# Spiking transformer block: linear attention, squared-ReLU feed-forward, spike counts

A Trainium2 kernel in raw Bass, and a series of changes to it. Each change is traced through the code, then its result is given.

The kernel runs raw engine programs over 64 tiles of 128 rows, grouped in 16 chunks of four, in two phases. In the first phase each tile is layer-normalised, split into fp16 high and low parts, transposed by DMA, projected with Wk and passed through elu plus one; PE accumulates a per-batch matrix G in the four `acc` banks while GpSimd sums the key features, and G is copied out at each batch boundary. A short chain of matmuls then builds per-batch attention matrices from G, Wv and Wo, and the second phase pipelines the query projection, normalisation, residual, feed-forward and spike thresholds over steps 4s + t. Cross-engine hand-overs, and most same-engine dependencies, are ordered by counting semaphores, most of whose targets are derived from the tile number. Several buffers share bytes across the phases, and the PSUM tensors `proj` and `acc` are reused throughout.

## The inputs

The reference program's inputs, by name, type and shape:

~~~text
L0_attn_x: float32 [4, 2048, 256]
L0_attn_Wq: float32 [256, 1024]
L0_attn_Wk: float32 [256, 1024]
L0_attn_Wv: float32 [256, 1024]
L0_attn_Wo: float32 [1024, 256]
L0_attn_bo: float32 [256]
L0_ffn_W_fc: float32 [1024, 256]
L0_ffn_W_proj: float32 [256, 1024]
~~~

## The kernel

This version passes the check below.

~~~python
from contextlib import ExitStack
import concourse.bass as bass
import numpy as np
from concourse import mybir
ACT = mybir.ActivationFunctionType
ALU = mybir.AluOpType
AX = mybir.AxisListType
F32 = mybir.dt.float32
F16 = mybir.dt.float16
P = 128
HI, LO = 0, 1
PRODUCTS = ((HI, HI), (HI, LO), (LO, HI))
LN_EPS = 1e-5
EXP_LN_SET = 6
Z_EPS = 1e-6
QK_SCALE = 16.0
FC_SCALE = 16.0
PROJ_SCALE = 256.0
QN_SCALE = 256.0
M_SCALE = 64.0
def spike_thresholds(beta=0.9, threshold=1.0, steps=5):
    f = np.float32
    def count(y):
        mem, n = f(0), 0
        for _ in range(steps):
            reset = f(1) if mem - f(threshold) > 0 else f(0)
            mem = f(f(f(beta) * mem) + y) - reset * f(threshold)
            n += int(mem - f(threshold) > 0)
        return n
    found = []
    for k in range(1, steps + 1):
        below, above = int(f(0.0).view(np.uint32)), int(f(4.0).view(np.uint32))
        while above - below > 1:
            mid = (below + above) // 2
            if count(np.uint32(mid).view(f)) >= k:
                above = mid
            else:
                below = mid
        found.append(float(np.uint32(below).view(f)))
    return found
def at(chunk, u):
    return chunk + u // 4, u % 4
def wait_past(eng, sem, count):
    if isinstance(count, int) and count <= 0:
        return
    eng.wait_ge(sem, count)
def wait_apart(eng, sem, count, met):
    if not isinstance(count, int):
        count = eng.snap(eng.to_reg(count))
        eng.wait_ge(*met)
    wait_past(eng, sem, count)
def build(nc, x_in, Wq_in, Wk_in, Wv_in, Wo_in, bo_in, Wfc_in, Wproj_in, out):
    B, N, D = x_in.shape
    HD = Wq_in.shape[1]
    F = Wfc_in.shape[0]
    DH = 64
    H = HD // DH
    C2 = D // P
    PAIRS = HD // P
    FB = F // P
    TILES = B * N // P
    CHUNKS = TILES // 4
    BATCH_CHUNKS = CHUNKS // B
    HALF = 512
    assert (D, HD, F, N) == (256, 1024, 1024, 2048)
    THRESHOLDS = spike_thresholds()
    x_rows = x_in.rearrange("b n d -> (b n) d")
    out_rows = out.rearrange("b n d -> (b n) d")
    xT_spill = nc.dram_tensor("xT_spill", [TILES * P, 2 * D], F16).ap()
    ctx = ExitStack()
    with ctx:
        def sb(name, shape, dt):
            return ctx.enter_context(nc.sbuf_tensor(name, shape, dt))
        def sem(name):
            return ctx.enter_context(nc.semaphore(name))
        def sems(name, n):
            return [sem(f"{name}{i}") for i in range(n)]
        wq = sb("wq", [P, 2, C2, HD], F16)
        wfcT = sb("wfcT", [P, 2, FB * C2, P], F16)
        wpT = sb("wpT", [P, 2, C2 * FB, P], F16)
        m_all = sb("m_all", [P, B * 2 * PAIRS * D], F16)
        stage = m_all[:, :].bitcast(F32).rearrange("p (w n) -> p w n", w=4)
        ks_all = sb("ks_all", [P, B * HD], F32)
        wnat = ks_all[:, :].bitcast(F16).rearrange("p (w h n) -> p w h n", w=2, h=2)
        qT = sb("qT", [P, 4, 2 * PAIRS, P], F16)
        kacc = qT[:, :, :, :].rearrange("p a b c -> p (a b c)").bitcast(F32).rearrange("p (b n) -> p b n", b=B)
        h = sb("h", [P, 2, 2, FB, HALF], F16)
        gT = h[:, :, :, :, :].rearrange("p a b c d -> p (a b c d)").bitcast(F32).rearrange(
            "p (b c n) -> p b c n", b=B, c=C2)
        x2 = sb("x2", [P, 16 * D], F32)
        wo = x2[:, 8 * D:8 * D + PAIRS * D].rearrange("p (j n) -> p j n", j=PAIRS)
        wv = sb("wv", [P, C2, HD], F32)
        xn2T = sb("xn2T", [P, 2, 2 * C2, HALF], F16)
        wk = xn2T[:, :, :, :].rearrange("p a b c -> p (a b c)").rearrange("p (h c n) -> p h c n", h=2, c=C2)
        h_f = sb("h_f", [P, 4, HALF], F32)
        kvT = h_f[:, :, :].rearrange("p a b -> p (a b)").rearrange("p (r j n) -> p r j n", r=2, j=PAIRS)
        h_r = sb("h_r", [P, 2, HALF], F32)
        feat = sb("feat", [P, 2, HD], F32)
        feat16 = sb("feat16", [P, 2, 2, HD], F16)
        xnat = sb("xnat", [P, 4, 2, D], F16)
        xT = sb("xT", [P, 4, 2 * C2, P], F16)
        x_t = sb("x_t", [P, 4, D], F32)
        xn = sb("xn", [P, 2, D], F32)
        out_t = sb("out_t", [P, 4, D], F32)
        spikes = sb("spikes", [P, D], F32)
        bo_all = sb("bo_all", [P, D], F32)
        ones = sb("ones", [P, P], F32)
        ln16 = sb("ln16", [P, 1], F32)
        eps = sb("eps", [P, 1], F32)
        bn6 = sb("bn6", [P, 4, 6], F32)
        mv = sb("mv", [P, 4, 2], F32)
        logv = sb("logv", [P, 4], F32)
        seed = sb("seed", [P, 4], F32)
        newt = sb("newt", [P, 4, 3], F32)
        zsum = sb("zsum", [P, 2, H], F32)
        zeps = sb("zeps", [P, 2, H], F32)
        rz = sb("rz", [P, 2, H], F32)
        rk = sb("rk", [P, PAIRS], F32)
        rks = sb("rks", [P, B, PAIRS], F32)
        proj = ctx.enter_context(nc.psum_tensor("proj", [P, 2, HD], F32))
        acc = ctx.enter_context(nc.psum_tensor("acc", [P, 4, HALF], F32))
        consts_ready = sem("consts_ready")
        kvT_zeroed = sem("kvT_zeroed")
        w_loaded = {n: sem(f"w_loaded_{n}") for n in ("fc", "proj", "q", "v", "o", "bo")}
        wk_loaded = sems("wk_loaded", 4)
        w_hi = sem("w_hi")
        w_split = sem("w_split")
        w_turned = sems("w_turned", 4)
        xa_loaded = sems("xa_loaded", 4)
        xnT_ready = sems("xnT_ready", 4)
        xnT_spilled = sems("xnT_spilled", 4)
        k_proj, k_neg, k_exp, k_elu = sem("k_proj"), sem("k_neg"), sem("k_exp"), sem("k_elu")
        k_hi, k_lo = sem("k_hi"), sem("k_lo")
        k_added = sem("k_added")
        g_done = sem("g_done")
        g_copied = [sem("g_copied_act"), sem("g_copied_dve")]
        chain_full = sem("chain_full")
        chain_free = sem("chain_free")
        rks_ready = sem("rks_ready")
        m_hi = sem("m_hi")
        xT_loaded = sems("xT_loaded", 4)
        xb_loaded = sems("xb_loaded", 4)
        q_proj, q_neg, q_exp, q_elu = sem("q_proj"), sem("q_neg"), sem("q_exp"), sem("q_elu")
        q_ks, q_z, q_zeps, q_rz = sem("q_ks"), sem("q_z"), sem("q_zeps"), sem("q_rz")
        q_norm, q_hi, q_lo = sem("q_norm"), sem("q_hi"), sem("q_lo")
        qT_ready = sems("qT_ready", 4)
        o_done, x_biased, x2_done = sem("o_done"), sem("x_biased"), sem("x2_done")
        xn2T_ready = sems("xn2T_ready", 4)
        f1_done, h_relu, h_sq, h_hi, h_lo = (sem(n) for n in ("f1_done", "h_relu", "h_sq", "h_hi", "h_lo"))
        f2_done = sem("f2_done")
        spike_steps = sem("spike_steps")
        out_ready = sem("out_ready")
        out_stored = sems("out_stored", 4)
        class LayerNorm:
            def __init__(self, name):
                self.bn, self.stats = sem(name + "_bn"), sem(name + "_stats")
                self.log, self.seed = sem(name + "_log"), sem(name + "_seed")
                self.newton = sem(name + "_newton")
                self.norm, self.hi, self.lo = sem(name + "_norm"), sem(name + "_hi"), sem(name + "_lo")
        ln1, ln2 = LayerNorm("ln1"), LayerNorm("ln2")
        block = ctx.enter_context(nc.Block())
        def live(c, u=0):
            return not isinstance(c, int) or 0 <= 4 * c + u < TILES
        def rows(c, u):
            return bass.ds((4 * c + u) * P, P)
        def x2_at(c, u):
            return x2[:, bass.ds((c % 4) * (4 * D) + u * D, D)]
        def m_at(c, part, j):
            return m_all[:, bass.ds((c // BATCH_CHUNKS) * (2 * PAIRS * D) + (part * PAIRS + j) * D, D)]
        def ks_at(c):
            return ks_all[:, bass.ds((c // BATCH_CHUNKS) * HD, HD)]
        def drains(c):
            return isinstance(c, int) and c >= CHUNKS - 2
        def y_at(c, u):
            return acc[:, 1 - (u % 2 if drains(c) else 0), 0:D]
        def quads(eng, body):
            for b in range(B):
                first = b * BATCH_CHUNKS
                body(first, b)
                end = first + BATCH_CHUNKS - (b == B - 1)
                with eng.Fori(first + 1, end) as c:
                    body(c, None)
            body(CHUNKS - 1, None)
            body(CHUNKS, None)
        def chunks(eng, body):
            for s in range(4):
                body(s, s % 2)
            with eng.Fori(0, (CHUNKS - 4) // 2) as i:
                body(2 * i + 4, 0)
                body(2 * i + 5, 1)
            for s in range(CHUNKS, CHUNKS + 4):
                body(s, s % 2)
        def kv_jobs(b):
            return [("ksum column", b, 0)] + [("kv", b, i) for i in range(2)]
        def m_jobs(b):
            return [("m", b, i) for i in range(PAIRS // 2)]
        CHAIN = {1: [("ksum", b, i) for b in range(B) for i in range(2)], 2: kv_jobs(0) + m_jobs(0)}
        for b in range(1, B):
            CHAIN[2 * b + 1], CHAIN[2 * b + 2] = kv_jobs(b), m_jobs(b)
        JOBS = [job for part in CHAIN.values() for job in part]
        def chain_part(s, t):
            part = CHAIN.get(4 * s + t, []) if isinstance(s, int) else []
            return [(JOBS.index(job), *job) for job in part]
        def through(*job):
            return JOBS.index(job) + 1
        def chain_bank(n):
            return acc[:, 1 + n % 3, :]
        def flat(w, part):
            return w[:, part, :, :].rearrange("p c n -> p (c n)")
        SPLIT = [("k", QK_SCALE, 0, [flat(wk, part) for part in (HI, LO)]),
                 ("fc", FC_SCALE, 1, [wnat[:, 0, part, :] for part in (HI, LO)]),
                 ("proj", PROJ_SCALE, 2, [wnat[:, 1, part, :] for part in (HI, LO)]),
                 ("q", QK_SCALE, 3, [flat(wq, part) for part in (HI, LO)])]
        def split_of(b, i):
            _, scale, place, parts = SPLIT[b]
            piece = slice(i * HALF, (i + 1) * HALF)
            return 4 * b + i, stage[:, place, piece], parts[HI][:, piece], parts[LO][:, piece], scale
        @block.sync
        def _(sp):
            met = (xa_loaded[0], 16)
            def load_x(c, u, loaded):
                sp.dma_start(x_t[:, u, :], x_rows[rows(c, u), :]).then_inc(loaded[u], 16)
            def load_piece(w, i):
                blocks, half = slice(2 * i, 2 * i + 2), slice(i % 2 * HALF, (i % 2 + 1) * HALF)
                if w == "fc":
                    src = Wfc_in.rearrange("(f p) d -> p f d", p=P)[:, blocks, :]
                elif w == "o":
                    src = Wo_in.rearrange("(j p) d -> p j d", p=P)[:, blocks, :]
                else:
                    src = {"k": Wk_in, "q": Wq_in, "v": Wv_in, "proj": Wproj_in}[w][i // 2 * P:(i // 2 + 1) * P, half]
                if w == "v":
                    dst = wv[:, i // 2, half]
                elif w == "o":
                    dst = wo[:, blocks, :]
                else:
                    place = [name for name, *_ in SPLIT].index(w)
                    dst = stage[:, place, i * HALF:(i + 1) * HALF]
                    if w == "fc":
                        dst = dst.rearrange("p (f d) -> p f d", f=2)
                sp.dma_start(dst, src).then_inc(wk_loaded[i] if w == "k" else w_loaded[w], 16)
            def turn_xn(c, u):
                wait_apart(sp, ln1.lo, 4 * c + u + 1, met)
                wait_apart(sp, k_proj, 4 * c + u - 3, met)
                wait_apart(sp, xnT_spilled[u], 16 * c, met)
                sp.dma_start_transpose(xT[:, u, :, :], xnat[:, u, :, :].rearrange("p h d -> p (h d)")
                                       ).then_inc(xnT_ready[u], 16)
            def spill_xn(c, u):
                wait_apart(sp, xnT_ready[u], 16 * (c + 1), met)
                sp.dma_start(xT_spill[rows(c, u), :], xT[:, u, :, :].rearrange("p a b -> p (a b)")
                             ).then_inc(xnT_spilled[u], 16)
            def load_x_a(c, u):
                wait_apart(sp, ln1.norm, 4 * c + u - 3, met)
                load_x(c, u, xa_loaded)
            load_x(0, 0, xa_loaded)
            load_x(0, 1, xa_loaded)
            for i in range(4):
                load_piece("k", i)
            load_x(0, 2, xa_loaded)
            load_x(0, 3, xa_loaded)
            sp.wait_ge(*met)
            turn_xn(0, 0)
            for u in range(4, 6):
                load_x_a(*at(0, u))
            turn_xn(0, 1)
            spill_xn(0, 0)
            def turn_weight(w, part, dst):
                sp.wait_ge(w_split, 8 + 4 * w)
                sp.dma_start_transpose(dst[:, part, :, :], wnat[:, w, part, :]).then_inc(w_turned[2 * w + part], 16)
            def a_chunk(c, loads=(), turns=()):
                for u in range(4):
                    if live(*at(c, u + 2)):
                        turn_xn(*at(c, u + 2))
                    if live(*at(c, u + 6)):
                        load_x_a(*at(c, u + 6))
                    if live(*at(c, u + 1)):
                        spill_xn(*at(c, u + 1))
                    for w in loads:
                        load_piece(w, u)
                    if u < len(turns):
                        turn_weight(*turns[u])
            a_chunk(0)
            a_chunk(1, loads=("fc", "v"))
            with sp.Fori(2, 6) as c:
                a_chunk(c)
            a_chunk(6, loads=("proj", "o"), turns=[(0, part, wfcT) for part in (HI, LO)])
            with sp.Fori(7, 10) as c:
                a_chunk(c)
            a_chunk(10, loads=("q",), turns=[(1, part, wpT) for part in (HI, LO)])
            sp.dma_start(bo_all[:, :], bo_in.partition_broadcast(P)).then_inc(w_loaded["bo"], 16)
            with sp.Fori(11, 14) as c:
                a_chunk(c)
            a_chunk(14)
            a_chunk(15)
            def load_xT(c, u):
                wait_apart(sp, q_proj, 4 * c + u - 3, met)
                sp.dma_start(xT[:, u, :, :].rearrange("p a b -> p (a b)"), xT_spill[rows(c, u), :]
                             ).then_inc(xT_loaded[u], 16)
            def load_x_b(c, u):
                wait_apart(sp, x2_done, 4 * c + u - 3, met)
                load_x(c, u, xb_loaded)
            def turn_q(c, u):
                wait_apart(sp, q_lo, 4 * c + u + 1, met)
                wait_apart(sp, o_done, 4 * c + u - 3, met)
                sp.dma_start_transpose(qT[:, u, :, :], feat16[:, u % 2, :, :].rearrange("p h n -> p (h n)")
                                       ).then_inc(qT_ready[u], 16)
            def turn_xn2(c, u, par):
                wait_apart(sp, ln2.lo, 4 * c + u + 1, met)
                wait_apart(sp, f1_done, FB * (c - 1), met)
                sp.dma_start_transpose(xn2T[:, par, :, u * P:(u + 1) * P], xnat[:, u, :, :].rearrange("p h d -> p (h d)")
                                       ).then_inc(xn2T_ready[u], 16)
            def store_out(c, u):
                wait_apart(sp, out_ready, 4 * c + u + 1, met)
                sp.dma_start(out_rows[rows(c, u), :], out_t[:, u, :]).then_inc(out_stored[u], 16)
            for u in range(4):
                sp.wait_ge(xnT_spilled[u], 16 * CHUNKS)
            sp.wait_ge(k_proj, TILES)
            for u in range(3):
                load_xT(0, u)
            sp.wait_ge(ln1.norm, TILES)
            def b_chunk(s, par):
                for t in range(4):
                    if live(*at(s, t - 5)):
                        c, u = at(s, t - 5)
                        turn_xn2(c, u, (par + (t - 5) // 4) % 2)
                    if live(*at(s, t + 3)):
                        load_xT(*at(s, t + 3))
                    if live(s, t):
                        load_x_b(s, t)
                    if live(*at(s, t - 15)):
                        store_out(*at(s, t - 15))
                    if live(*at(s, t - 2)):
                        if isinstance(s, int) and 4 * s + t - 2 == 0:
                            sp.wait_ge(chain_full, len(CHAIN[1]))
                        turn_q(*at(s, t - 2))
            for s in range(4):
                b_chunk(s, s % 2)
            with sp.Fori(0, (CHUNKS - 6) // 2) as i:
                b_chunk(2 * i + 4, 0)
                b_chunk(2 * i + 5, 1)
            for s in range(CHUNKS - 2, CHUNKS + 4):
                b_chunk(s, s % 2)
            for u in range(4):
                sp.wait_ge(out_stored[u], 16 * CHUNKS)
        @block.tensor
        def _(pe):
            def project(slot, u, w):
                for half in range(2):
                    n = 0
                    for c2 in range(C2):
                        for left, right in PRODUCTS:
                            n += 1
                            mm = pe.matmul(proj[:, slot, half * HALF:(half + 1) * HALF], xT[:, u, left * C2 + c2, :],
                                           w[:, right, c2, half * HALF:(half + 1) * HALF],
                                           start=(n == 1), stop=(n == C2 * len(PRODUCTS)))
                return mm
            def k_tile(c, u):
                pe.wait_ge(xnT_ready[u], 16 * (c + 1))
                wait_past(pe, k_elu, 4 * c + u - 1)
                project(u % 2, u, wk).then_inc(k_proj, 1)
            def g_tile(c, u, first):
                pe.wait_ge(k_lo, 4 * c + u + 1)
                for c2 in range(C2):
                    for half in range(2):
                        if first:
                            wait_past(pe, g_copied[c2], 2 * (c // BATCH_CHUNKS - 1) + half + 1)
                        for n, (left, right) in enumerate(PRODUCTS):
                            mm = pe.matmul(acc[:, c2 * 2 + half, :], xnat[:, u, left, c2 * P:(c2 + 1) * P],
                                           feat16[:, u % 2, right, half * HALF:(half + 1) * HALF],
                                           start=(first and n == 0), stop=True, skip_group_check=True)
                mm.then_inc(g_done, 1)
            def a_chunk(c, b):
                for u in range(4):
                    if live(*at(c, u + 1)):
                        k_tile(*at(c, u + 1))
                    if live(*at(c, u - 1)):
                        g_tile(*at(c, u - 1), b is not None and u == 1)
            pe.wait_ge(w_split, 4)
            k_tile(0, 0)
            quads(pe, a_chunk)
            def chain_job(n, kind, b, i):
                bank = chain_bank(n)
                wait_past(pe, chain_free, n - 2)
                if kind == "ksum":
                    mm = pe.matmul(bank, ones[:, :], kacc[:, b, i * HALF:(i + 1) * HALF], start=True, stop=True)
                elif kind == "ksum column":
                    pe.wait_ge(chain_free, through("ksum", b, 1))
                    for j in range(PAIRS):
                        o = b * HD + j * P
                        mm = pe.transpose(bank[:, j:j + 1], ks_all[0:1, o:o + P], ones[0:1, 0:1])
                elif kind == "kv":
                    for j in range(4 * i, 4 * i + 4):
                        for c2 in range(C2):
                            mm = pe.matmul(bank[:, (j % 4) * P:(j % 4 + 1) * P], wv[:, c2, j * P:(j + 1) * P],
                                           gT[:, b, c2, j * P:(j + 1) * P], start=(c2 == 0), stop=(c2 == C2 - 1))
                else:
                    pe.wait_ge(chain_free, through("kv", b, 1))
                    for j in (2 * i, 2 * i + 1):
                        mm = pe.matmul(bank[:, (j % 2) * D:(j % 2 + 1) * D], kvT[:, b % 2, j, :], wo[:, j, :],
                                       start=True, stop=True)
                mm.then_inc(chain_full, 1)
            def q_tile(c, u):
                pe.wait_ge(xT_loaded[u], 16 * (c + 1))
                wait_past(pe, q_elu, 4 * c + u - 1)
                project(u % 2, u, wq).then_inc(q_proj, 1)
            def o_tile(c, u):
                pe.wait_ge(qT_ready[u], 16 * (c + 1))
                wait_past(pe, x2_done, 4 * c + u)
                n = 0
                for j in range(PAIRS):
                    for left, right in PRODUCTS:
                        n += 1
                        mm = pe.matmul(acc[:, 0, 0:D], qT[:, u, left * PAIRS + j, :], m_at(c, right, j),
                                       start=(n == 1), stop=(n == PAIRS * len(PRODUCTS)))
                mm.then_inc(o_done, 1)
            def f1_block(c, par, f):
                if f == 0:
                    for u in range(4):
                        pe.wait_ge(xn2T_ready[u], 16 * (c + 1))
                wait_past(pe, h_sq, FB * c + f - 1)
                n = 0
                for c2 in range(C2):
                    for left, right in PRODUCTS:
                        n += 1
                        mm = pe.matmul(acc[:, 2 + f % 2, :], wfcT[:, left, f * C2 + c2, :], xn2T[:, par, right * C2 + c2, :],
                                       start=(n == 1), stop=(n == C2 * len(PRODUCTS)))
                mm.then_inc(f1_done, 1)
            def f2_tile(c, par, u):
                if u == 0:
                    pe.wait_ge(h_lo, FB * (c + 1))
                ahead = drains(c) and (c, u) != (CHUNKS - 2, 0)
                wait_past(pe, spike_steps, 5 * (4 * c + u - ahead))
                n = 0
                for f in range(FB):
                    for left, right in PRODUCTS:
                        n += 1
                        mm = pe.matmul(y_at(c, u), h[:, par, left, f, u * P:(u + 1) * P], wpT[:, right, f::FB, :],
                                       start=(n == 1), stop=(n == FB * len(PRODUCTS)))
                mm.then_inc(f2_done, 1)
            def b_chunk(s, par):
                for t in range(4):
                    for job in chain_part(s, t):
                        if job[0] == 0:
                            pe.wait_ge(k_added, TILES + 1)
                            for copied in g_copied:
                                pe.wait_ge(copied, 2 * B)
                            pe.wait_ge(consts_ready, 2)
                            pe.wait_ge(w_loaded["v"], 64)
                            pe.wait_ge(w_loaded["o"], 64)
                        chain_job(*job)
                    if live(s, t):
                        q_tile(s, t)
                    c, quarter = at(s, t - 9)
                    if live(c, quarter):
                        if isinstance(c, int) and 4 * c + quarter == 0:
                            pe.wait_ge(chain_free, len(JOBS))
                            pe.wait_ge(m_hi, B * PAIRS)
                            for i in range(4):
                                pe.wait_ge(w_turned[i], 16)
                        f1_block(c, (par + (t - 9) // 4) % 2, 2 * quarter)
                        f1_block(c, (par + (t - 9) // 4) % 2, 2 * quarter + 1)
                    c, u = at(s, t - 3)
                    if live(c, u):
                        if isinstance(c, int) and 4 * c + u == 0:
                            pe.wait_ge(chain_free, through("m", 0, PAIRS // 2 - 1))
                            pe.wait_ge(m_hi, PAIRS)
                        o_tile(c, u)
                    c, u = at(s, t - 13)
                    if live(c, u):
                        if isinstance(c, int) and (c, u) == (CHUNKS - 2, 0):
                            pe.wait_ge(x2_done, TILES)
                        f2_tile(c, (par + (t - 13) // 4) % 2, u)
            pe.wait_ge(w_split, 16)
            pe.wait_ge(k_elu, TILES)
            chunks(pe, b_chunk)
        @block.scalar
        def _(act):
            def seed_rstd(ln, c, u):
                act.wait_ge(ln.stats, 4 * c + u + 1)
                act.activation(logv[:, u:u + 1], mv[:, u, 1:2], ACT.Ln, bias=eps[:, :]).then_inc(ln.log, 1)
                act.wait_ge(ln.log, 4 * c + u + 1)
                act.activation(seed[:, u:u + 1], logv[:, u:u + 1], ACT.Exp, scale=-0.5).then_inc(ln.seed, 1)
            def xn_hi(ln, c, u):
                act.wait_ge(ln.norm, 4 * c + u + 1)
                act.activation(xnat[:, u, HI, :], xn[:, u % 2, :], ACT.Copy).then_inc(ln.hi, 1)
            def exp_part(slot, u, neg, exp, count):
                act.activation(feat[:, u % 2, :], proj[:, slot, :], ACT.Relu, scale=-1.0 / QK_SCALE).then_inc(neg, 1)
                act.wait_ge(neg, count)
                act.activation(feat[:, u % 2, :], feat[:, u % 2, :], ACT.Exp, bias=ln16[:, :], scale=-1.0).then_inc(exp, 1)
            def k_exp_tile(c, u):
                act.wait_ge(k_proj, 4 * c + u + 1)
                wait_past(act, k_lo, 4 * c + u - 1)
                wait_past(act, k_added, 4 * c + u if live(c, u - 2) else 0)
                exp_part(u % 2, u, k_neg, k_exp, 4 * c + u + 1)
            def k_hi_tile(c, u):
                act.wait_ge(k_elu, 4 * c + u + 1)
                wait_past(act, g_done, 4 * c + u - 1)
                act.activation(feat16[:, u % 2, HI, :], feat[:, u % 2, :], ACT.Copy).then_inc(k_hi, 1)
            def copy_g(b):
                act.wait_ge(g_done, 4 * BATCH_CHUNKS * (b + 1))
                for half in range(2):
                    act.activation(gT[:, b, 0, half * HALF:(half + 1) * HALF], acc[:, half, :], ACT.Copy).then_inc(g_copied[0], 1)
            def split_hi(b, i):
                n, src, hi, _, scale = split_of(b, i)
                if b == 0:
                    act.wait_ge(wk_loaded[i], 16)
                elif i == 0:
                    act.wait_ge(w_loaded[SPLIT[b][0]], 64)
                act.activation(hi, src, ACT.Copy, scale=scale).then_inc(w_hi, 1)
            def xn_hi_a(c, u):
                wait_past(act, g_done, 4 * c + u - 3)
                xn_hi(ln1, c, u)
            def a_chunk(c, b):
                for u in range(4):
                    if live(*at(c, u - 1)):
                        k_hi_tile(*at(c, u - 1))
                    if live(*at(c, u + 2)):
                        xn_hi_a(*at(c, u + 2))
                    if b and u == 0:
                        copy_g(b - 1)
                    if live(c, u):
                        k_exp_tile(c, u)
                    if live(*at(c, u + 3)):
                        seed_rstd(ln1, *at(c, u + 3))
                    if b:
                        split_hi(b, u)
            nc.scalar.add_instruction(mybir.InstLoadActFuncSet(
                act_func_set_id=EXP_LN_SET, name=nc.get_next_instruction_name(), engine=mybir.EngineType.Activation))
            act.wait_ge(consts_ready, 3)
            for u in range(2):
                seed_rstd(ln1, 0, u)
                xn_hi_a(0, u)
            for i in range(4):
                split_hi(0, i)
            seed_rstd(ln1, 0, 2)
            quads(act, a_chunk)
            copy_g(B - 1)
            def m_hi_job(n, kind, b, i):
                if kind == "m":
                    act.wait_ge(chain_full, n + 1)
                    act.wait_ge(rks_ready, b + 1)
                    for j in (2 * i, 2 * i + 1):
                        act.activation(m_at(b * BATCH_CHUNKS, HI, j), chain_bank(n)[:, (j % 2) * D:(j % 2 + 1) * D],
                                       ACT.Copy, scale=rks[:, b, j:j + 1]).then_inc(m_hi, 1)
            def q_exp_tile(c, u):
                act.wait_ge(q_proj, 4 * c + u + 1)
                wait_past(act, q_lo, 4 * c + u - 1)
                exp_part(u % 2, u, q_neg, q_exp, 4 * c + u + 1)
            def q_hi_tile(c, u):
                act.wait_ge(q_norm, 4 * c + u + 1)
                if live(*at(c, u - 2)):
                    c2, u2 = at(c, u - 2)
                    act.wait_ge(qT_ready[u2], 16 * (c2 + 1))
                act.activation(feat16[:, u % 2, HI, :], feat[:, u % 2, :], ACT.Copy).then_inc(q_hi, 1)
            def xn_hi_b(c, u):
                wait_past(act, xn2T_ready[u], 16 * c)
                xn_hi(ln2, c, u)
            def relu_block(c, f):
                act.wait_ge(f1_done, FB * c + f + 1)
                wait_past(act, h_sq, FB * c + f - 1)
                act.activation(h_r[:, f % 2, :], acc[:, 2 + f % 2, :], ACT.Relu,
                               scale=1.0 / FC_SCALE ** 2).then_inc(h_relu, 1)
            def h_hi_block(c, par, f):
                act.wait_ge(h_sq, FB * c + f + 1)
                wait_past(act, f2_done, 4 * (c - 1))
                act.activation(h[:, par, HI, f, :], h_f[:, f % 4, :], ACT.Copy).then_inc(h_hi, 1)
            def b_chunk(s, par):
                for t in range(4):
                    if live(*at(s, t - 4)):
                        seed_rstd(ln2, *at(s, t - 4))
                    for job in chain_part(s, t):
                        m_hi_job(*job)
                    if live(s, t):
                        q_exp_tile(s, t)
                    c, quarter = at(s, t - 9)
                    if live(c, quarter):
                        relu_block(c, 2 * quarter)
                        relu_block(c, 2 * quarter + 1)
                        h_hi_block(c, (par + (t - 9) // 4) % 2, 2 * quarter)
                        h_hi_block(c, (par + (t - 9) // 4) % 2, 2 * quarter + 1)
                    if live(*at(s, t - 4)):
                        xn_hi_b(*at(s, t - 4))
                    if live(*at(s, t - 1)):
                        q_hi_tile(*at(s, t - 1))
            act.wait_ge(g_done, TILES)
            act.wait_ge(k_lo, TILES)
            act.wait_ge(k_added, TILES + 1)
            act.wait_ge(w_split, 16)
            chunks(act, b_chunk)
        @block.vector
        def _(dve):
            def ln_stats(ln, src, c, u):
                dve.bn_stats(bn6[:, u, :], src).then_inc(ln.bn, 1)
                wait_apart(dve, ln.bn, 4 * c + u + 1, (consts_ready, 3))
                dve.bn_aggr(mv[:, u, :], bn6[:, u, :]).then_inc(ln.stats, 1)
            def ln_steps(ln, src, c, u):
                n = 3 * (4 * c + u)
                r0, p, q, r1 = seed[:, u:u + 1], newt[:, u, 0:1], newt[:, u, 1:2], newt[:, u, 2:3]
                dve.wait_ge(ln.seed, 4 * c + u + 1)
                dve.tensor_scalar(p, mv[:, u, 1:2], LN_EPS, r0, ALU.add, ALU.mult).then_inc(ln.newton, 1)
                yield
                dve.wait_ge(ln.newton, n + 1)
                dve.tensor_scalar(q, p, r0, -0.5, ALU.mult, ALU.mult).then_inc(ln.newton, 1)
                yield
                dve.wait_ge(ln.newton, n + 2)
                dve.tensor_scalar(r1, q, 1.5, r0, ALU.add, ALU.mult).then_inc(ln.newton, 1)
                yield
                dve.wait_ge(ln.newton, n + 3)
                dve.tensor_scalar(xn[:, u % 2, :], src, mv[:, u, 0:1], r1, ALU.subtract, ALU.mult).then_inc(ln.norm, 1)
            def xn_lo(ln, c, u):
                dve.wait_ge(ln.hi, 4 * c + u + 1)
                dve.tensor_tensor(xnat[:, u, LO, :], xn[:, u % 2, :], xnat[:, u, HI, :], ALU.subtract).then_inc(ln.lo, 1)
            def elu_plus_one(slot, u):
                return dve.scalar_tensor_tensor(out=feat[:, u % 2, :], in0=proj[:, slot, :], scalar=QK_SCALE,
                                                in1=feat[:, u % 2, :], op0=ALU.add, op1=ALU.max)
            def split_lo(b, i):
                n, src, hi, lo, scale = split_of(b, i)
                dve.wait_ge(w_hi, n + 1)
                dve.scalar_tensor_tensor(out=lo, in0=src, scalar=scale, in1=hi, op0=ALU.mult,
                                         op1=ALU.subtract).then_inc(w_split, 1)
            def copy_g(b):
                dve.wait_ge(g_done, 4 * BATCH_CHUNKS * (b + 1))
                for half in range(2):
                    dve.tensor_copy(gT[:, b, 1, half * HALF:(half + 1) * HALF], acc[:, 2 + half, :]).then_inc(g_copied[1], 1)
            def stats_a(c, u):
                wait_apart(dve, xa_loaded[u], 16 * (c + 1), (consts_ready, 3))
                ln_stats(ln1, x_t[:, u, :], c, u)
            def norm_a(c, u):
                return ln_steps(ln1, x_t[:, u, :], c, u)
            def k_lo_tile(c, u):
                dve.wait_ge(k_hi, 4 * c + u + 1)
                dve.tensor_tensor(feat16[:, u % 2, LO, :], feat[:, u % 2, :], feat16[:, u % 2, HI, :],
                                  ALU.subtract).then_inc(k_lo, 1)
            def a_chunk(c, b):
                for u in range(4):
                    if live(*at(c, u + 2)):
                        for _ in norm_a(*at(c, u + 2)):
                            pass
                    if live(*at(c, u + 3)):
                        stats_a(*at(c, u + 3))
                    if live(*at(c, u - 1)):
                        k_lo_tile(*at(c, u - 1))
                    if live(*at(c, u + 2)):
                        xn_lo(ln1, *at(c, u + 2))
                    if b and u == 0:
                        copy_g(b - 1)
                    if live(c, u):
                        dve.wait_ge(k_exp, 4 * c + u + 1)
                        elu_plus_one(u % 2, u).then_inc(k_elu, 1)
                    if b:
                        split_lo(b, u)
            dve.memset(ln16[:, :], float(np.log(QK_SCALE))).then_inc(consts_ready, 1)
            dve.memset(eps[:, :], LN_EPS).then_inc(consts_ready, 1)
            dve.memset(ones[:, :], 1.0).then_inc(consts_ready, 1)
            dve.wait_ge(consts_ready, 3)
            for u in range(2):
                stats_a(0, u)
            for u in range(2):
                for _ in norm_a(0, u):
                    pass
                xn_lo(ln1, 0, u)
            for i in range(4):
                split_lo(0, i)
            stats_a(0, 2)
            quads(dve, a_chunk)
            copy_g(B - 1)
            def chain_read(n, kind, b, i):
                bank = chain_bank(n)
                dve.wait_ge(chain_full, n + 1)
                if kind == "ksum":
                    o = b * HD + i * HALF
                    dve.tensor_copy(ks_all[:, o:o + HALF], bank).then_inc(chain_free, 1)
                elif kind == "ksum column":
                    dve.reciprocal(rk[:, :], bank[:, 0:PAIRS]).then_inc(chain_free, 1)
                    dve.wait_ge(chain_free, n + 1)
                    dve.tensor_scalar(rks[:, b, :], rk[:, :], M_SCALE, None, ALU.mult).then_inc(rks_ready, 1)
                elif kind == "kv":
                    if i == 0 and b >= 2:
                        dve.wait_ge(chain_full, through("m", b - 2, PAIRS // 2 - 1))
                    src = bank.rearrange("p (j n) -> p j n", j=4)
                    for head in range(2):
                        own = slice(head * DH, (head + 1) * DH)
                        copied = dve.tensor_copy(kvT[own, b % 2, 4 * i:4 * i + 4, own], src[own, :, own])
                    copied.then_inc(chain_free, 1)
                else:
                    dve.wait_ge(m_hi, PAIRS * b + 2 * i + 2)
                    dve.wait_ge(rks_ready, b + 1)
                    for j in (2 * i, 2 * i + 1):
                        lo = dve.scalar_tensor_tensor(
                            out=m_at(b * BATCH_CHUNKS, LO, j), in0=bank[:, (j % 2) * D:(j % 2 + 1) * D],
                            scalar=rks[:, b, j:j + 1], in1=m_at(b * BATCH_CHUNKS, HI, j), op0=ALU.mult, op1=ALU.subtract)
                    lo.then_inc(chain_free, 1)
            def spike_step(c, u, k):
                n = 5 * (4 * c + u) + k
                y = y_at(c, u)
                level = THRESHOLDS[k] * PROJ_SCALE
                if k == 0:
                    dve.wait_ge(f2_done, 4 * c + u + 1)
                    wait_past(dve, out_ready, 4 * c + u)
                    dve.tensor_scalar(spikes[:, :], y, level, None, ALU.is_gt).then_inc(spike_steps, 1)
                else:
                    dve.wait_ge(spike_steps, n)
                    dve.scalar_tensor_tensor(out=spikes[:, :], in0=y, scalar=level, in1=spikes[:, :],
                                             op0=ALU.is_gt, op1=ALU.add).then_inc(spike_steps, 1)
            def write_out(c, u):
                dve.wait_ge(spike_steps, 5 * (4 * c + u) + 5)
                wait_past(dve, out_stored[u], 16 * c)
                dve.scalar_tensor_tensor(out=out_t[:, u, :], in0=spikes[:, :], scalar=1.0 / len(THRESHOLDS),
                                         in1=x2_at(c, u), op0=ALU.mult, op1=ALU.add).then_inc(out_ready, 1)
            def q_steps(c, u):
                slot, n = u % 2, 4 * c + u
                heads = feat[:, slot, :].rearrange("p (h d) -> p h d", h=H)
                dve.wait_ge(q_exp, n + 1)
                elu_plus_one(slot, u).then_inc(q_elu, 1)
                yield
                dve.wait_ge(q_elu, n + 1)
                if isinstance(c, int) and n == 0:
                    dve.wait_ge(chain_free, through("ksum", 0, 1))
                if isinstance(c, int) and n == 1:
                    dve.wait_ge(chain_free, through("ksum", B - 1, 1))
                dve.tensor_tensor(feat[:, slot, :], feat[:, slot, :], ks_at(c), ALU.mult).then_inc(q_ks, 1)
                yield
                dve.wait_ge(q_ks, n + 1)
                dve.tensor_reduce(zsum[:, slot, :], heads, AX.X, ALU.add).then_inc(q_z, 1)
                yield
                dve.wait_ge(q_z, n + 1)
                dve.tensor_scalar(zeps[:, slot, :], zsum[:, slot, :], Z_EPS * QK_SCALE ** 2, 1.0 / QN_SCALE,
                                  ALU.add, ALU.mult).then_inc(q_zeps, 1)
                yield
                dve.wait_ge(q_zeps, n + 1)
                wait_past(dve, q_norm, n - 1)
                dve.reciprocal(rz[:, slot, :], zeps[:, slot, :]).then_inc(q_rz, 1)
                yield
            def residual(c, u):
                dve.wait_ge(o_done, 4 * c + u + 1)
                dve.wait_ge(x_biased, 4 * c + u + 1)
                dve.scalar_tensor_tensor(out=x2_at(c, u), in0=acc[:, 0, 0:D], scalar=1.0 / (QN_SCALE * M_SCALE),
                                         in1=x_t[:, u, :], op0=ALU.mult, op1=ALU.add).then_inc(x2_done, 1)
            def stats_b(c, u):
                wait_apart(dve, x2_done, 4 * c + u + 1, (consts_ready, 3))
                ln_stats(ln2, x2_at(c, u), c, u)
            def square_block(c, f):
                dve.wait_ge(h_relu, FB * c + f + 1)
                wait_past(dve, h_lo, FB * c + f - 3)
                dve.tensor_tensor(h_f[:, f % 4, :], acc[:, 2 + f % 2, :], h_r[:, f % 2, :], ALU.mult).then_inc(h_sq, 1)
            def b_chunk(s, par):
                for t in range(4):
                    jobs = chain_part(s, t)
                    q = q_steps(*at(s, t - 1)) if live(*at(s, t - 1)) else iter(())
                    for k in range(5):
                        next(q, None)
                        for job in jobs[2 * k:2 * k + 2]:
                            chain_read(*job)
                        if live(*at(s, t - 14)):
                            spike_step(*at(s, t - 14), k)
                    if live(*at(s, t - 14)):
                        write_out(*at(s, t - 14))
                    c, u = at(s, t - 4)
                    norm = ln_steps(ln2, x2_at(c, u), c, u) if live(c, u) else iter(())
                    c, quarter = at(s, t - 9)
                    for k in range(2):
                        next(norm, None)
                        if live(c, quarter):
                            square_block(c, 2 * quarter + k)
                    for _ in norm:
                        pass
                    if live(*at(s, t - 3)):
                        residual(*at(s, t - 3))
                    if live(*at(s, t - 4)):
                        xn_lo(ln2, *at(s, t - 4))
                    if live(*at(s, t - 3)):
                        stats_b(*at(s, t - 3))
            for i in range(4):
                dve.wait_ge(w_turned[i], 16)
            dve.wait_ge(kvT_zeroed, 1)
            chunks(dve, b_chunk)
        @block.gpsimd
        def _(pool):
            pool.memset(kacc, 0.0).then_inc(k_added, 1)
            pool.memset(h_f[:, :, :], 0.0).then_inc(kvT_zeroed, 1)
            for b in range(B):
                with pool.Fori(b * BATCH_CHUNKS, (b + 1) * BATCH_CHUNKS) as c:
                    for u in range(4):
                        pool.wait_ge(k_elu, 4 * c + u + 1)
                        pool.wait_ge(k_added, 4 * c + u + 1)
                        pool.tensor_tensor(kacc[:, b, :], kacc[:, b, :], feat[:, u % 2, :], ALU.add).then_inc(k_added, 1)
            def bias_x(c, u):
                pool.wait_ge(xb_loaded[u], 16 * (c + 1))
                pool.tensor_tensor(x_t[:, u, :], x_t[:, u, :], bo_all[:, :], ALU.add).then_inc(x_biased, 1)
            def normalise_q(c, u):
                heads = feat[:, u % 2, :].rearrange("p (h d) -> p h d", h=H)
                pool.wait_ge(q_rz, 4 * c + u + 1)
                pool.tensor_tensor(heads, heads, rz[:, u % 2, :].unsqueeze(2).to_broadcast([P, H, DH]),
                                   ALU.mult).then_inc(q_norm, 1)
            def q_lo_tile(c, u):
                pool.wait_ge(q_hi, 4 * c + u + 1)
                pool.tensor_tensor(feat16[:, u % 2, LO, :], feat[:, u % 2, :], feat16[:, u % 2, HI, :],
                                   ALU.subtract).then_inc(q_lo, 1)
            def h_lo_block(c, par, f):
                pool.wait_ge(h_hi, FB * c + f + 1)
                pool.tensor_tensor(h[:, par, LO, f, :], h_f[:, f % 4, :], h[:, par, HI, f, :],
                                   ALU.subtract).then_inc(h_lo, 1)
            def b_chunk(s, par):
                for t in range(4):
                    if live(*at(s, t - 2)):
                        q_lo_tile(*at(s, t - 2))
                        bias_x(*at(s, t - 2))
                    if live(*at(s, t - 1)):
                        normalise_q(*at(s, t - 1))
                    c, quarter = at(s, t - 9)
                    if live(c, quarter):
                        h_lo_block(c, (par + (t - 9) // 4) % 2, 2 * quarter)
                        h_lo_block(c, (par + (t - 9) // 4) % 2, 2 * quarter + 1)
            pool.wait_ge(w_loaded["bo"], 16)
            chunks(pool, b_chunk)
_INS = ['L0_attn_x', 'L0_attn_Wq', 'L0_attn_Wk', 'L0_attn_Wv', 'L0_attn_Wo', 'L0_attn_bo', 'L0_ffn_W_fc', 'L0_ffn_W_proj']
def kernel(**inputs):
    import numpy as _np
    import concourse.bacc as _bacc
    from concourse import mybir as _mybir
    from concourse.bass_utils import run_bass_kernel_spmd as _run
    nc = _bacc.Bacc("TRN2", target_bir_lowering=False, num_devices=1)
    arrays, args = {}, []
    for name in _INS:
        a = _np.ascontiguousarray(inputs[name])
        arrays[f"in_{name}_dram"] = a
        args.append(nc.dram_tensor(f"in_{name}_dram", a.shape, _mybir.dt.from_np(a.dtype), kind="ExternalInput").ap())
    shape = arrays["in_L0_attn_x_dram"].shape
    args.append(nc.dram_tensor("out_0_dram", shape, _mybir.dt.float32, kind="ExternalOutput").ap())
    build(nc, *args)
    r = _run(nc, [arrays], core_ids=[0])
    return r.results[0]["out_0_dram"]
~~~

## The check

Each version is built for the chip and then run in the instruction-level simulator with its race detector on. The run must end, and the outputs must be finite and agree with the reference within bounds. A version can fail by a data race (a PSUM bank conflict among them), a semaphore race, a deadlock, NaN or inf, wrong values, a read of memory that it has not written, or a refusal by the build. The simulator fills memory that was never written with NaN and refuses most reads of bytes that still belong to an earlier tile.

## Change 1, to the kernel above

~~~diff
--- before.py
+++ after.py
@@ -133,7 +133,7 @@
         k_hi, k_lo = sem("k_hi"), sem("k_lo")
         k_added = sem("k_added")
         g_done = sem("g_done")
-        g_copied = [sem("g_copied_act"), sem("g_copied_dve")]
+        g_copied = sem("g_copied")
         chain_full = sem("chain_full")
         chain_free = sem("chain_free")
         rks_ready = sem("rks_ready")
@@ -361,8 +361,6 @@
                 pe.wait_ge(k_lo, 4 * c + u + 1)
                 for c2 in range(C2):
                     for half in range(2):
-                        if first:
-                            wait_past(pe, g_copied[c2], 2 * (c // BATCH_CHUNKS - 1) + half + 1)
                         for n, (left, right) in enumerate(PRODUCTS):
                             mm = pe.matmul(acc[:, c2 * 2 + half, :], xnat[:, u, left, c2 * P:(c2 + 1) * P],
                                            feat16[:, u % 2, right, half * HALF:(half + 1) * HALF],
@@ -373,7 +371,10 @@
                     if live(*at(c, u + 1)):
                         k_tile(*at(c, u + 1))
                     if live(*at(c, u - 1)):
-                        g_tile(*at(c, u - 1), b is not None and u == 1)
+                        first = b is not None and u == 1
+                        if first:
+                            wait_past(pe, g_copied, 4 * b)
+                        g_tile(*at(c, u - 1), first)
             pe.wait_ge(w_split, 4)
             k_tile(0, 0)
             quads(pe, a_chunk)
@@ -438,17 +439,16 @@
                 mm.then_inc(f2_done, 1)
             def b_chunk(s, par):
                 for t in range(4):
+                    if live(s, t):
+                        q_tile(s, t)
                     for job in chain_part(s, t):
                         if job[0] == 0:
                             pe.wait_ge(k_added, TILES + 1)
-                            for copied in g_copied:
-                                pe.wait_ge(copied, 2 * B)
+                            pe.wait_ge(g_copied, 4 * B)
                             pe.wait_ge(consts_ready, 2)
                             pe.wait_ge(w_loaded["v"], 64)
                             pe.wait_ge(w_loaded["o"], 64)
                         chain_job(*job)
-                    if live(s, t):
-                        q_tile(s, t)
                     c, quarter = at(s, t - 9)
                     if live(c, quarter):
                         if isinstance(c, int) and 4 * c + quarter == 0:
@@ -497,8 +497,9 @@
                 act.activation(feat16[:, u % 2, HI, :], feat[:, u % 2, :], ACT.Copy).then_inc(k_hi, 1)
             def copy_g(b):
                 act.wait_ge(g_done, 4 * BATCH_CHUNKS * (b + 1))
-                for half in range(2):
-                    act.activation(gT[:, b, 0, half * HALF:(half + 1) * HALF], acc[:, half, :], ACT.Copy).then_inc(g_copied[0], 1)
+                for bank in range(4):
+                    act.activation(gT[:, b, bank // 2, bank % 2 * HALF:(bank % 2 + 1) * HALF], acc[:, bank, :],
+                                   ACT.Copy).then_inc(g_copied, 1)
             def split_hi(b, i):
                 n, src, hi, _, scale = split_of(b, i)
                 if b == 0:
@@ -515,14 +516,14 @@
                         k_hi_tile(*at(c, u - 1))
                     if live(*at(c, u + 2)):
                         xn_hi_a(*at(c, u + 2))
-                    if b and u == 0:
-                        copy_g(b - 1)
                     if live(c, u):
                         k_exp_tile(c, u)
                     if live(*at(c, u + 3)):
                         seed_rstd(ln1, *at(c, u + 3))
                     if b:
                         split_hi(b, u)
+                    if b and u == 1:
+                        copy_g(b - 1)
             nc.scalar.add_instruction(mybir.InstLoadActFuncSet(
                 act_func_set_id=EXP_LN_SET, name=nc.get_next_instruction_name(), engine=mybir.EngineType.Activation))
             act.wait_ge(consts_ready, 3)
@@ -567,10 +568,10 @@
                 for t in range(4):
                     if live(*at(s, t - 4)):
                         seed_rstd(ln2, *at(s, t - 4))
+                    if live(s, t):
+                        q_exp_tile(s, t)
                     for job in chain_part(s, t):
                         m_hi_job(*job)
-                    if live(s, t):
-                        q_exp_tile(s, t)
                     c, quarter = at(s, t - 9)
                     if live(c, quarter):
                         relu_block(c, 2 * quarter)
@@ -641,8 +642,6 @@
                         k_lo_tile(*at(c, u - 1))
                     if live(*at(c, u + 2)):
                         xn_lo(ln1, *at(c, u + 2))
-                    if b and u == 0:
-                        copy_g(b - 1)
                     if live(c, u):
                         dve.wait_ge(k_exp, 4 * c + u + 1)
                         elu_plus_one(u % 2, u).then_inc(k_elu, 1)
@@ -662,7 +661,6 @@
                 split_lo(0, i)
             stats_a(0, 2)
             quads(dve, a_chunk)
-            copy_g(B - 1)
             def chain_read(n, kind, b, i):
                 bank = chain_bank(n)
                 dve.wait_ge(chain_full, n + 1)
~~~

The change gives all four copies in copy_g to ACT under one g_copied semaphore, moves them and the PE wait, and places q_tile and q_exp_tile ahead of the chain jobs. Two things are to be checked: whether ACT can reach copy_g while PE waits for g_copied at 4 * b, and whether the reordered b_chunk steps wait only on counts that other engines can still raise.

`copy_g(b - 1)` now closes ACT's `u == 1` step of `a_chunk(4b, b)` and needs `g_done` at 16b. PE raises that in `g_tile(4b - 1, 3)` at its own `u == 0`, ahead of `wait_past(pe, g_copied, 4 * b)` at `u == 1`. Before the copies ACT also needs `k_proj` at 16b + 2, from `k_tile(4b, 1)`, again at PE's `u == 0`. `k_hi_tile(4b, 0)` and `xn_hi_a(4b, 3)` ask `g_done` for 16b - 1 and 16b. ACT thus reaches the copies while PE is parked, and four increments per batch make exactly 4b. The call after `quads` brings 16, the `4 * B` of job 0; DVE makes no call.

In step T of `b_chunk`, `q_tile` needs `q_elu` at T - 1, which DVE raises first in step T - 1. `q_exp_tile` needs `q_proj` at T + 1, now ahead of step T's chain jobs, and `q_lo` at T - 1, which rests on ACT's `q_hi_tile` in step T - 1. Neither needs step T's `m_hi`, so ACT goes on to `m_hi_job`, DVE's `chain_read` frees the banks, and PE's jobs finish.

Verdict: it passes the check.

Result: the version passed the check.

## Change 2, on top of change 1

This one passes the check and is taken as given; a later change starts from it.

~~~diff
--- before.py
+++ after.py
@@ -618,10 +618,6 @@
                 dve.wait_ge(w_hi, n + 1)
                 dve.scalar_tensor_tensor(out=lo, in0=src, scalar=scale, in1=hi, op0=ALU.mult,
                                          op1=ALU.subtract).then_inc(w_split, 1)
-            def copy_g(b):
-                dve.wait_ge(g_done, 4 * BATCH_CHUNKS * (b + 1))
-                for half in range(2):
-                    dve.tensor_copy(gT[:, b, 1, half * HALF:(half + 1) * HALF], acc[:, 2 + half, :]).then_inc(g_copied[1], 1)
             def stats_a(c, u):
                 wait_apart(dve, xa_loaded[u], 16 * (c + 1), (consts_ready, 3))
                 ln_stats(ln1, x_t[:, u, :], c, u)
~~~

## Change 3, on top of change 2

~~~diff
--- before.py
+++ after.py
@@ -428,8 +428,7 @@
             def f2_tile(c, par, u):
                 if u == 0:
                     pe.wait_ge(h_lo, FB * (c + 1))
-                ahead = drains(c) and (c, u) != (CHUNKS - 2, 0)
-                wait_past(pe, spike_steps, 5 * (4 * c + u - ahead))
+                wait_past(pe, spike_steps, 5 * (4 * c + u - drains(c)))
                 n = 0
                 for f in range(FB):
                     for left, right in PRODUCTS:
~~~

The change makes f2_tile subtract drains(c) directly in its spike_steps wait, so tile (CHUNKS - 2, 0) uses the same formula as the other tiles of the last two chunks. Two things are to be checked: whether the spike_steps count covers every read of the acc bank that tile (CHUNKS - 2, 0) overwrites, and whether the wait is unchanged where c is a loop register.

With 16 chunks, tile (CHUNKS - 2, 0) is (14, 0), tile 56. `drains(14)` is true, so its wait is 5 * (56 - 1) = 275; the version it starts from waited for 280. `y_at(14, 0)` is `acc[:, 1, 0:D]`. Tile 55 lies in chunk 13, where `drains` is false, so its `y` is that same bank. DVE's `spike_step` reads it five times, carrying `spike_steps` from 275 to 280, so 275 covers reads through tile 54 only.

PE's other waits do not reach those reads. `x2_done` at 64 comes from DVE step 66, and `h_lo` and `h_sq` at 120 rest on squares of DVE step 68. Tile 55's spike steps are in DVE step 69, and `f2_tile(14, 0)` is in PE step 69. Its first matmul can write the bank while DVE still reads it, for example in the k = 2 read behind `dve.wait_ge(spike_steps, n)` with n = 277. The Trainium skill's page "PSUM — Partial Sum Buffer" says the hardware does not arbitrate such a pair.

For a register `c`, `drains(c)` is False, as `ahead` was, so that wait is unchanged.

Verdict: it fails with a data race.

Result: the version failed with a data race.

~~~text
PsumBankConflict: PSUM bank conflict (core 0): PE WRITE(acc) and the earlier DVE READ(acc) both use PSUM bank 5, partitions 0-31, and nothing orders them: the earlier instruction is DVE instruction #1944 and engine PE is only synchronized with DVE instructions through #1941. Two engines may not access one 2048-byte PSUM bank within the same 32-partition quadrant at the same time, reads included and whether or not their bytes overlap (here partitions 0-127 on DVE and 0-127 on PE): the bank is one single-ported RAM per partition and the hardware does not arbitrate. On trn2 the NEFF runs to completion and NRT reports TRAINIUM_NC_ERROR_TYPE_PSUM_COLLISION (NRT_EXEC_COMPLETED_WITH_ERR, code 1004), a colliding read can return corrupted data and a colliding Activation or DVE write is mostly dropped; measured for every pairing of a PE write, an Activation read or write and a DVE read or write in one block, clean across quadrants and across banks. Order the two with a semaphore wait, or put them on different banks. (neuron-cc's scheduler fences such pairs, in a pass concourse does not run; Tile serializes the accesses to each PSUM bank.)
[cut]
~~~

## Change 4, to the kernel above

~~~diff
--- before.py
+++ after.py
@@ -311,11 +311,12 @@
             def store_out(c, u):
                 wait_apart(sp, out_ready, 4 * c + u + 1, met)
                 sp.dma_start(out_rows[rows(c, u), :], out_t[:, u, :]).then_inc(out_stored[u], 16)
-            for u in range(4):
+            for u in range(3):
                 sp.wait_ge(xnT_spilled[u], 16 * CHUNKS)
+                sp.wait_ge(k_proj, TILES - 3 + u)
+                load_xT(0, u)
+            sp.wait_ge(xnT_spilled[3], 16 * CHUNKS)
             sp.wait_ge(k_proj, TILES)
-            for u in range(3):
-                load_xT(0, u)
             sp.wait_ge(ln1.norm, TILES)
             def b_chunk(s, par):
                 for t in range(4):
@@ -353,6 +354,10 @@
                                            w[:, right, c2, half * HALF:(half + 1) * HALF],
                                            start=(n == 1), stop=(n == C2 * len(PRODUCTS)))
                 return mm
+            def q_tile(c, u):
+                pe.wait_ge(xT_loaded[u], 16 * (c + 1))
+                wait_past(pe, q_elu, 4 * c + u - 1)
+                project(u % 2, u, wq).then_inc(q_proj, 1)
             def k_tile(c, u):
                 pe.wait_ge(xnT_ready[u], 16 * (c + 1))
                 wait_past(pe, k_elu, 4 * c + u - 1)
~~~

The change issues the first three load_xT calls one slot at a time, each after its own xnT_spilled and k_proj waits, and adds an earlier definition of q_tile. Two things are to be checked: whether k_proj at TILES - 3 + u means the last K matmuls reading xT slot u are done, and whether xnT_spilled[u] at 16 * CHUNKS covers that slot's spill and the xT_spill rows loaded.

`k_tile` attaches one `k_proj` increment to the last matmul of each tile. With 16 chunks, the last K tile using `xT[:, u, :, :]` is (15, u), tile 60 + u, and it brings the count to 61 + u, which is `TILES - 3 + u`. The Trainium skill's page "TensorE: Matmul & The Clock Gate" says matmuls complete in program order, so every K matmul on slot u is finished. K tiles still running read other slots, and the load writes slot u alone.

`spill_xn` adds 16 to `xnT_spilled[u]` once per chunk, so `16 * CHUNKS` = 256 is the whole total: every spill of slot u has read its source and landed. That includes chunk 0's, which wrote the `rows(0, u)` that `load_xT(0, u)` reads.

SP has issued every transpose and spill by the end of `a_chunk(15)`, so PE can raise `k_proj` while SP waits. The waits for slot 3 and for `TILES` still precede `b_chunk`, where `load_xT(0, 3)` stands. The earlier `q_tile` has the same body as the later definition, which rebinds the name before `b_chunk` runs.

Verdict: it passes the check.

Result: the version passed the check.
